# A change to a kernel

A Trainium2 kernel in raw Bass. Each change is traced through the code before it is run; then its result is given, and at the end why.

## The inputs

From the reference program:

~~~python
kernel_name = 'mk_gnn_resnorm_d4_gnn_r8_0bbd6f'
~~~

The reference program's inputs, by name, type and shape:

~~~text
x: float32 [12500, 128]
src: int32 [200000]
dst: int32 [200000]
L0_gnn_W1_l: float32 [128, 128]
L0_gnn_b1: float32 [128]
L0_gnn_W1_r: float32 [128, 128]
L0_gnn_W2_l: float32 [128, 128]
L0_gnn_b2: float32 [128]
L0_gnn_W2_r: float32 [128, 128]
L1_gnn_eps: float32 [1]
L1_gnn_W1: float32 [128, 128]
L1_gnn_b1: float32 [128]
L1_gnn_g1: float32 [128]
L1_gnn_beta1: float32 [128]
L1_gnn_W2: float32 [128, 128]
L1_gnn_b2: float32 [128]
L1_gnn_g2: float32 [128]
L1_gnn_beta2: float32 [128]
L2_gnn_W: float32 [128, 256]
L2_gnn_b: float32 [128]
L3_gnn_W: float32 [128, 128]
L3_gnn_a: float32 [1, 256]
~~~

## The kernel

This version passes the check below. Parts that the changes do not touch are left out, as marked.

~~~python
import concourse.bass as bass
from concourse import mybir
from contextlib import ExitStack
P = 128
D = 128
N_NODES = 12500
N_EDGES = 200000
J = 8
CHUNK = P * J
CHUNKS = -(-N_EDGES // CHUNK)
EDGES = CHUNKS * CHUNK
COLS = CHUNKS * J
BLOCKS = -(-N_NODES // P)
NODES = BLOCKS * P
PAD_NODE = NODES - 1
STEPS = 3 * BLOCKS + 1
EMPTY = STEPS - (CHUNKS + BLOCKS - 1)
ACC_BLOCKS = BLOCKS + EMPTY
TURNS = CHUNKS - 1
RING = 4
LAPS = CHUNKS // RING
ROW = D + 2
G = 2
GROUPS = BLOCKS // G
W = G * P
LOT = 7
LOTS = BLOCKS // LOT
DST_SHIFT = 14
BLOCK_SHIFT = 7
BIG = 3.0e38
LN_EPS = 1e-5
BN_EPS = 1e-5
# ... lines 33 to 39 stand in the diff
    def __init__(self, engine, sem):
        self.engine, self.sem, self.n, self.offset = engine, sem, 0, 0
    def up(self, instruction):
        self.n += 1
        instruction.then_inc(self.sem, 1)
    def done(self):
        self.engine.wait_ge(self.sem, self.offset + self.n)
    def link(self, instruction):
        self.up(instruction)
        self.done()
    def enter(self, i, per):
        self.at, self.per, self.offset = self.n, per, i * per
    def leave(self, times):
        assert self.n - self.at == self.per, (self.n - self.at, self.per)
        self.n = self.at + self.per * times
        self.offset = 0
def gnn(nc, A, out):
    fp32, bf16, i32 = mybir.dt.float32, mybir.dt.bfloat16, mybir.dt.int32
    ALU, ACT = mybir.AluOpType, mybir.ActivationFunctionType
    ds = bass.ds
    with ExitStack() as ctx:
        def sb(name, shape, dt=fp32):
            return ctx.enter_context(nc.sbuf_tensor(name, shape, dt))
        def sem(name):
            return ctx.enter_context(nc.semaphore(name))
        def dram(name, shape, dt=fp32):
            return nc.dram_tensor(name, shape, dt, kind="Internal").ap()
        h1_rows = dram("h1_rows", (NODES, D))
# ... lines 68 to 72 left out
        place_dram = dram("place_dram", (EDGES,), i32)
        pair_dram = dram("pair_dram", (EDGES,), i32)
        sorted_dram = dram("sorted_dram", (EDGES, 1), i32)
        col_dram = dram("col_dram", (EDGES,), i32)
        p_dram = dram("p_dram", (NODES,))
        acc = sb("acc", [P, ACC_BLOCKS, D + 1])
        X = sb("X", [P, BLOCKS, D])
        Y = sb("Y", [P, ACC_BLOCKS * D])
        key = sb("key", [P, COLS], mybir.dt.int16)
        ring = sb("ring", [P, RING * J, ROW])
        onehot = sb("onehot", [P, 3, J, P])
        work = sb("work", [P, 2, J * P])
# ... lines 85 to 95 left out
        below = sb("below", [P, P])
        ones = sb("ones", [P, P])
        ones_bf = sb("ones_bf", [P, 1], bf16)
        part_i = sb("part_i", [P, 1], i32)
        iota_f = sb("iota_f", [P, STEPS])
        part_f = sb("part_f", [P, 1])
        first_node = sb("first_node", [P, ACC_BLOCKS])
        samp = sb("samp", [P, 2], i32)
        sampf = sb("sampf", [P, 2])
        srow = sb("srow", [1, CHUNKS], i32)
        chunk_at = sb("chunk_at", [1, 2, STEPS], i32)
        steps_to = sb("steps_to", [1, 2, CHUNKS], i32)
        count = sb("count", [P, BLOCKS])
        offs = sb("offs", [P, BLOCKS])
# ... lines 110 to 119 left out
        ps = ctx.enter_context(nc.psum_tensor("ps", [P, 8, 512], fp32))
        Yn = Y[:, 0:NODES].rearrange("p (b f) -> p b f", f=D)
        acc_flat = acc[:, :, :].rearrange("p b f -> p (b f)")
        acc_z = acc[:, 0:BLOCKS, 0:D]
        acc_wh = acc_flat[:, 0:BLOCKS * ROW].rearrange("p (b r) -> p b r", r=ROW)
# ... lines 125 to 140 stand in the diff
        lot_b = hot[:, 1, 0:LOT * D].rearrange("p (b f) -> p b f", f=D)
        lot_c = hot[:, 2, 0:LOT * D].rearrange("p (b f) -> p b f", f=D)
# ... lines 143 to 158 stand in the diff
            sqrt_in sqrt_out settled normed x1_out gin_ready rows_turned rows_copied scanned back_turned
            back_copied pick_ready scores_ready weights_ready p_ready
            p_turned p_row p_out p_loaded wa_mm wa_ready h_ready e_ready out_stored
            """.split()}
        idx_here, gathered, scattered, place_here, row_stored = (
# ... lines 164 to 167 left out
        fed, turned, copied, mixed, used, stored = (
            {n: sem(f"{w}_{n}") for n in ("sage1", "sage2", "gin1", "gin2", "gin3", "edge", "gat")}
# ... lines 170 to 174 left out
        def settle(engine):
            engine.sem_inc(S["settled"], 1)
        def grouped(engine, body, first=None, last=None):
# ... lines 178 to 185 left out
        def _(sp):
            def load(dst, src, s):
                sp.dma_start(dst, src).then_inc(S[s], 16)
# ... lines 189 to 195 left out
            def announce(q, r, lap):
                sp.wait_ge(gathered[r], 16 * J * (q * LAPS + lap + 1))
# ... lines 198 to 208 left out
            def feed_scatter(q):
                lap0, n = scatter_from[q], SCATTER_AFTER[q]
                for r in range(RING):
                    stage_place(r, lap0 * RING + r)
                with sp.Fori(lap0, lap0 + n - 1) as lap:
                    for r in range(RING):
                        sp.wait_ge(scattered[r], 16 * J * (lap + 1))
                        settle(sp)
                        stage_place(r, (lap + 1) * RING + r)
                for r in range(RING):
                    sp.wait_ge(scattered[r], 16 * J * (lap0 + n))
            first_idx(SAGE1)
            dst = A["dst_before"][1:EDGES + 1]
            firsts = dst.rearrange("(c e) -> c e", e=CHUNK)
# ... lines 223 to 241 left out
            load(X[:, :, :], A["x"].rearrange("(b p) f -> p b f", p=P), "consts_loaded")
            sp.wait_ge(S["pair_ready"], 1)
            load(by_chunk(pair_dram), as_chunks(raw_key), "pair_out")
            sp.wait_ge(S["starts_ready"], 1)
# ... lines 246 to 276 stand in the diff
                             ).then_inc(starts_here[a], 16)
            def store_max(r, c):
                sp.dma_start(max_rows.rearrange("(c p j) f -> c p j f", p=P, j=J)[ds(c, 1), :, :, :]
                             .rearrange("o p j f -> p (o j) f"),
                             ring[:, r * J:(r + 1) * J, 0:D]).then_inc(row_stored[r], 16)
            def edge_chunk(c, lap, r, first=False, refill=True):
# ... lines 283 to 285 left out
                if not first or r >= 1:
                    sp.wait_ge(S["scanned"], c)
                    settle(sp)
                if refill or r < RING - 1:
                    load_starts((r + 1) % 2, c + 1)
                if not first or r >= 2:
# ... lines 292 to 297 stand in the diff
            with sp.Fori(1, LAPS - 1) as lap:
                for r in range(RING):
                    edge_chunk(lap * RING + r, lap, r)
            for r in range(RING):
                edge_chunk(CHUNKS - RING + r, LAPS - 1, r, refill=False)
# ... lines 303 to 308 stand in the diff
            load(p_dram.rearrange("(b p) -> b p", p=P), lot_a.rearrange("p b f -> p (b f)")[0:BLOCKS, 0:P], "p_out")
            sp.wait_ge(S["p_out"], 16)
            load(Y[:, 0:NODES], p_dram.partition_broadcast(P), "p_loaded")
            feed_gathers(GAT)
            full = N_NODES // P
            with sp.Fori(0, LOTS - 1) as m:
                sp.wait_ge(S["normed"], LOTS + m + 1)
# ... lines 316 to 319 left out
            sp.wait_ge(S["normed"], 2 * LOTS)
# ... lines 321 to 323 left out
            sp.dma_start(out[full * P:N_NODES, :], X[0:N_NODES - full * P, full, :]).then_inc(S["out_stored"], 16)
            sp.wait_ge(S["out_stored"], 16 * (LOTS + 1))
        @block.gpsimd
        def _(pool):
            pool.iota(iota_i[:, :], [[1, STEPS]], base=0, channel_multiplier=0).then_inc(S["iotas"], 1)
            pool.iota(part_i[:, :], [[1, 1]], base=0, channel_multiplier=1).then_inc(S["iotas"], 1)
            def gather_chunk(q, r):
                cols = ROW if q == GAT else D
                for j in range(J):
                    pool.indirect_dma_start(
                        ring[:, r * J + j, 0:cols], None, table[q],
                        bass.IndirectOffsetOnAxis(idx_ring[:, r, j:j + 1], 0)).then_inc(gathered[r], 16)
            def gathers(q):
# ... lines 337 to 342 stand in the diff
                        if q == EDGE:
                            pool.wait_ge(row_stored[r], 16 * lap)
                        else:
                            side = int(q == GAT)
                            n = pool.value_load(steps_to[0:1, side, ds((lap - 1) * RING + r, 1)],
                                                min_val=1, max_val=STEPS)
                            pool.wait_ge(S["steps_done"], n + WALKS_BEFORE[q] * STEPS)
                        pool.sem_inc(S["pool_turn"], 1)
                        gather_chunk(q, r)
            def scatters(q):
                with pool.Fori(scatter_from[q], scatter_from[q] + SCATTER_AFTER[q]) as lap:
                    for r in range(RING):
                        pool.wait_ge(place_here[r], 32 * (lap + 1))
                        pool.sem_inc(S["pool_turn"], 1)
                        for j in range(J):
# ... lines 358 to 365 stand in the diff
            pool.wait_ge(S["x1_out"], 16 * LOTS)
            gathers(GIN)
            scatters(GIN)
            pool.wait_ge(stored["edge"], 16 * GROUPS)
            gathers(EDGE)
            for r in range(RING):
                pool.wait_ge(row_stored[r], 16 * LAPS)
            with pool.Fori(0, LOTS // 2) as i:
                for half in range(2):
                    pool.wait_ge(S["pick_ready"], 2 * i + half + 1)
                    pool.sem_inc(S["pool_turn"], 1)
                    for b in range(LOT):
                        pool.indirect_dma_start(
# ... lines 379 to 386 stand in the diff
            def mm(o, lhsT, rhs, start=True, stop=True):
                return nc.tensor.matmul(o, lhsT, rhs, start=start, stop=stop)
            def turn(o, a):
                return nc.tensor.transpose(o, a, ident[:, :])
            def path_sum(done):
# ... lines 392 to 404 stand in the diff
                                  .rearrange("p o f -> p (o f)"),
# ... lines 406 to 414 stand in the diff
                    mix_of(g - 1, 1 - half)
                grouped(pe, both, first=turn_of, last=mix_of)
            def bank(which, half):
                return ps[:, which + half, :]
            def turn_sage(n):
                def f(g, half):
                    pe.wait_ge(fed[n], g + 1)
                    o = bank(TURN_BANK, half)
                    for i in range(2 * G):
                        last = turn(o[:, i * P:(i + 1) * P], fed_b[:, half, i, :])
                    last.then_inc(turned[n], 1)
                return f
            def mix_sage(n, layer):
                def f(g, half):
                    pe.wait_ge(copied[n], g + 1)
                    o = bank(MIX_BANK, half)
                    for i in range(G):
                        at = o[:, i * D:(i + 1) * D]
                        mm(at, ones[0:1, :], sage_bias[0:1, layer, :], stop=False)
                        mm(at, turned_b[:, half, i, :], wts[f"l{layer + 1}"][:, :], start=False, stop=False)
                        last = mm(at, turned_b[:, half, G + i, :], wts[f"r{layer + 1}"][:, :], start=False)
                    last.then_inc(mixed[n], 1)
                return f
            def turn_nodes(n):
                def f(g, half):
                    pe.wait_ge(fed[n], g + 1)
                    for i in range(G):
                        last = turn(bank(TURN_BANK, half)[:, i * P:(i + 1) * P], fed_b[:, half, i, :])
                    last.then_inc(turned[n], 1)
# ... lines 444 to 450 left out
            def mix_nodes(n, w, w_own, bias=None):
                def f(g, half):
                    pe.wait_ge(copied[n], g + 1)
                    pe.wait_ge(used[n], g + 1)
# ... lines 455 to 457 left out
                    for i in range(G):
                        at = bank(OWN_BANK, half)[:, i * D:i * D + own]
                        if bias is not None:
                            mm(at, ones[0:1, :], bias, stop=False)
                        last = mm(at, turned_b[:, half, i, :], w_own, start=bias is None)
                    last.then_inc(mixed[n], 1)
                return f
            pe.wait_ge(S["ready_consts"], 1)
            pe.wait_ge(S["tabled"], 1)
            path_sum(S["tables_mm"])
# ... lines 468 to 477 stand in the diff
            walk(SAGE2)
            dense("sage2", turn_sage("sage2"), mix_sage("sage2", 1))
            walk(GIN)
            dense("gin1", turn_nodes("gin1"), mix_gin("gin1", wts["g1"]))
            grouped(pe, mix_gin("gin2", wts["g2"]))
            def turn_back(g, half):
                pe.wait_ge(copied["gin3"], g + 1)
                for i in range(G):
                    last = turn(bank(MIX_BANK, half)[:, i * P:(i + 1) * P], turned_b[:, half, i, :])
# ... lines 487 to 495 stand in the diff
                    last = turn(ps[:, 2 * (r % 2) + j // 4, (j % 4) * P:(j % 4 + 1) * P],
                                ring[:, r * J + j, 0:D])
                last.then_inc(S["rows_turned"], 1)
            def back_turn(c, r):
                pe.wait_ge(S["scanned"], c + 1)
                for j in range(J):
# ... lines 502 to 507 stand in the diff
                back_turn(r - 1, r - 1)
            with pe.Fori(1, LAPS) as lap:
                for r in range(RING):
                    rows_turn(lap * RING + r, r)
# ... lines 512 to 517 stand in the diff
        @block.scalar
        def _(act):
            chain = Tally(act, S["act_chain"])
# ... lines 521 to 526 left out
            def copy_turned(n, width):
                def f(g, half):
                    act.wait_ge(turned[n], g + 1)
                    nc.scalar.copy(turned_b[:, half, 0:width, :].rearrange("p q n -> p (q n)"),
                                   ps[:, TURN_BANK + half, 0:width * P]).then_inc(copied[n], 1)
# ... lines 532 to 537 left out
            def store_group(n, rows, src, cols):
                act.dma_start(rows.rearrange("(g b p) f -> g p b f", p=P, b=G)[ds(cols, 1), :, :, :]
                              .rearrange("o p b f -> p (o b) f"), src).then_inc(stored[n], 16)
            def use_sage1(g, half):
                act.wait_ge(mixed["sage1"], g + 1)
                to = acc[:, ds(g * G, G), 0:D]
                nc.scalar.activation(to, ps[:, MIX_BANK + half, 0:W].rearrange("p (i f) -> p i f", i=G),
                                     ACT.Relu).then_inc(used["sage1"], 1)
                act.wait_ge(used["sage1"], g + 1)
# ... lines 547 to 607 left out
            def use_gat(g, half):
                act.wait_ge(mixed["gat"], g + 1)
                frm = ps[:, MIX_BANK + half, :].rearrange("p (i f) -> p i f", i=G)
                chain.up(nc.scalar.copy(acc_wh[:, ds(g * G, G), 0:D], frm[:, :, 0:D]))
# ... lines 612 to 625 stand in the diff
            root()
        @block.vector
        def _(dve):
            v = nc.vector
            chain = Tally(dve, S["dve_chain"])
            up, link = chain.up, chain.link
            roots = [0]
            def wide(t, n):
                return t.unsqueeze(2).to_broadcast([P, t.shape[1], n])
            def path_tables(side, mask, tabled, mm_done):
                for a, n in ((0, P), (1, TURNS - P)):
                    if mask:
                        up(v.tensor_scalar(samp[0:n, a:a + 1], samp[0:n, a:a + 1], mask, BLOCK_SHIFT,
                                           ALU.bitwise_and, ALU.logical_shift_right))
                    else:
                        up(v.tensor_scalar(samp[0:n, a:a + 1], samp[0:n, a:a + 1], BLOCK_SHIFT, None,
                                           ALU.logical_shift_right))
                if mask:
                    link(v.tensor_scalar(srow[:, 0:TURNS], srow[:, 0:TURNS], mask, BLOCK_SHIFT,
                                         ALU.bitwise_and, ALU.logical_shift_right))
                else:
                    link(v.tensor_scalar(srow[:, 0:TURNS], srow[:, 0:TURNS], BLOCK_SHIFT, None,
                                         ALU.logical_shift_right))
                up(v.scalar_tensor_tensor(out=sampf[:, 0:1], in0=samp[:, 0:1], scalar=0.0, in1=part_f[:, :],
                                          op0=ALU.add, op1=ALU.add))
                up(v.scalar_tensor_tensor(out=sampf[0:TURNS - P, 1:2], in0=samp[0:TURNS - P, 1:2],
                                          scalar=float(P), in1=part_f[0:TURNS - P, :], op0=ALU.add, op1=ALU.add))
                link(v.scalar_tensor_tensor(out=steps_to[:, side, 0:TURNS], in0=srow[:, 0:TURNS], scalar=1.0,
                                            in1=iota_f[0:1, 0:TURNS], op0=ALU.add, op1=ALU.add))
                up(v.tensor_scalar(before[:, 0, :], iota_f[:, :], sampf[:, 0:1], None, ALU.is_gt))
                v.tensor_scalar(before[0:TURNS - P, 1, :], iota_f[0:TURNS - P, :], sampf[0:TURNS - P, 1:2],
                                None, ALU.is_gt).then_inc(tabled, 1)
                dve.wait_ge(mm_done, 1)
                v.tensor_copy(chunk_at[:, side, :], ps[0:1, SIDE_BANK, 0:STEPS]).then_inc(tabled, 1)
                dve.wait_ge(tabled, 2)
            def one_hot(side, k, buf):
                c = dve.value_load(chunk_at[0:1, side, ds(k, 1)], min_val=0, max_val=CHUNKS - 1)
                b = (k - c).with_bounds(min_val=0, max_val=ACC_BLOCKS - 1)
                ins = v.scalar_tensor_tensor(
                    out=onehot[:, buf, :, :], in0=wide(key[:, ds(c * J, J)], P), scalar=first_node[:, ds(b, 1)],
                    in1=iota_f[:, 0:P].unsqueeze(1).to_broadcast([P, J, P]), op0=ALU.subtract, op1=ALU.is_equal)
                return c, b, ins
            def add_step(q, k, buf):
                side, base = int(q == GAT), WALKS_BEFORE[q] * STEPS
                c = dve.value_load(chunk_at[0:1, side, ds(k, 1)], min_val=0, max_val=CHUNKS - 1)
                b = (k - c).with_bounds(min_val=0, max_val=ACC_BLOCKS - 1)
                to = acc[:, ds(b, 1), :].rearrange("p o f -> p (o f)")
                dve.wait_ge(S["acc_done"], k + (base + WALKS_BEFORE[q] + 1))
                dve.wait_ge(S["steps_done"], k + (base + 1))
# ... lines 675 to 706 stand in the diff
                                         ring[:, ds((c & (RING - 1)) * J, J), D + 1], ALU.add))
                    v.scalar_tensor_tensor(out=score[:, a, :], in0=score[:, a, :], scalar=LRELU_SLOPE,
                                           in1=score[:, a, :], op0=ALU.mult, op1=ALU.max
# ... lines 710 to 721 stand in the diff
                    for n in range(2, 8):
                        step(6 * i + n, n)
                    chain.leave((STEPS - 7) // 6)
# ... lines 725 to 731 stand in the diff
                settle(dve)
                for i in range(n):
                    up(v.bn_stats(lstat[:, i, :], at(i)))
# ... lines 735 to 740 left out
            def norm_scale():
                chain.done()
                v.tensor_scalar(rstd[:, :], mv[:, :, 1], LN_EPS, None, ALU.add).then_inc(S["sqrt_in"], 1)
# ... lines 744 to 746 left out
            def norm_block(b, to=None):
                at = X[:, ds(b, 1), :].rearrange("p o f -> p (o f)")
                return v.tensor_scalar(at if to is None else to, at, mv[:, ds(b, 1), 0:1].rearrange("p o t -> p (o t)"),
                                       rstd[:, ds(b, 1)], ALU.subtract, ALU.mult)
            def norm_lots():
                with dve.Fori(0, LOTS) as m:
                    for i in range(LOT):
                        last = norm_block(m * LOT + i)
                    last.then_inc(S["normed"], 1)
            def norm_groups(n, out_of):
                norm_scale()
                def make(g, half):
                    for i in range(G):
                        last = norm_block(g * G + i, fed_b[:, half, i, :])
# ... lines 761 to 792 left out
            dve.wait_ge(S["iotas"], 2)
# ... lines 794 to 801 left out
            up(v.tensor_scalar(ident[:, :], iota_f[:, 0:P], part_f[:, :], None, ALU.is_equal))
            chain.done()
            dve.wait_ge(S["keys_loaded"], 16 * 7)
# ... lines 805 to 817 stand in the diff
            up(v.tensor_scalar(eps1[:, :], eps1[:, :], 1.0, None, ALU.add))
# ... lines 819 to 827 stand in the diff
            dve.wait_ge(S["degrees_ready"], 1)
# ... lines 829 to 858 stand in the diff
                                            op0=ALU.max, op1=ALU.add))
                norm_stats(lambda i: X[:, ds(g * G + i, 1), :].rearrange("p o f -> p (o f)"), G, g * G)
            sage2_feed = feed("sage2", lambda g, half: mean(g, half, Yn))
# ... lines 862 to 868 stand in the diff
            walk(GIN)
            def gin_in(g, half):
# ... lines 871 to 877 left out
            def gin_out(n, layer):
                def f(g, half):
                    dve.wait_ge(mixed[n], g + 1)
                    ins = v.tensor_scalar(Y[:, ds(g * W, W)], ps[:, MIX_BANK + half, 0:W],
                                          vecs[:, 3 * layer:3 * layer + 1], None, ALU.add)
                    ins.then_inc(used[n], 1)
                    dve.wait_ge(used[n], g + (1 if n == "gin1" else 2))
# ... lines 885 to 887 left out
            def gin_scale(layer):
                chain.done()
                link(v.bn_aggr(bn[:, layer, 0:2], stats[:, :, :].rearrange("p g t -> p (g t)")))
                v.tensor_scalar(bn[:, layer, 1:2], bn[:, layer, 1:2], BN_EPS, None, ALU.add).then_inc(S["sqrt_in"], 1)
# ... lines 892 to 896 left out
                v.tensor_tensor(bn[:, layer, 3:4], vecs[:, 3 * layer + 2:3 * layer + 3], bn[:, layer, 3:4],
                                ALU.subtract).then_inc(S["gin_ready"], 1)
# ... lines 899 to 903 left out
            dve.sem_inc(used["gin2"], 1)
# ... lines 905 to 913 left out
            dve.sem_inc(used["gin3"], 1)
            def gin3_out(g, half):
                dve.wait_ge(mixed["gin3"], g + 1)
                v.tensor_tensor(x_group(g), x_group(g), mix_out(half), ALU.add).then_inc(used["gin3"], 1)
                dve.wait_ge(used["gin3"], g + 2)
# ... lines 919 to 921 left out
            dve.sem_inc(used["edge"], 1)
            def edge_own(g, half):
# ... lines 924 to 934 stand in the diff
                if not first:
                    dve.wait_ge(S["scanned"], c)
# ... lines 937 to 939 left out
                v.tensor_tensor_scan(out=maxT[:, a, :], data0=starts_b[:, a, :], data1=rowsT[:, a, :],
                                     initial=-BIG if first else maxT[:, 1 - a, J * P - 1:J * P],
# ... lines 942 to 961 left out
            dve.wait_ge(S["back_copied"], CHUNKS)
            pick(0, 0)
            with dve.Fori(0, LOTS // 2 - 1) as i:
# ... lines 965 to 968 left out
                edge_out(2 * i + 1, 1, i)
                chain.leave(LOTS // 2 - 1)
# ... lines 971 to 983 stand in the diff
            dve.wait_ge(S["p_turned"], 1)
            v.tensor_copy(lot_a.rearrange("p b f -> p (b f)")[0:BLOCKS, 0:P], ps[0:BLOCKS, SIDE_BANK, 0:P]
                          ).then_inc(S["p_row"], 1)
            dve.wait_ge(S["p_loaded"], 16)
            dve.wait_ge(stored["gat"], 16 * GROUPS)
# ... lines 989 to 1038 left out
~~~

## The check

Each version is built for the chip and then run in the instruction-level simulator with its race detector on. The run must end, and the outputs must be finite and agree with the reference within bounds. A version can fail by a data race, a semaphore race, a deadlock, NaN or inf, wrong values, a read of memory that it has not written, or a refusal by the build. The simulator fills memory that was never written with NaN and refuses most reads of bytes that still belong to an earlier tile. The race detector takes semaphore waits and drains, with what follows from them, as order. Queue order serves between TensorE's matmuls and transposes, except in the row-tile case below; on another engine it does not order a compute instruction's write after an earlier compute instruction's read, whatever the distance. It also counts as data races, when nothing orders them, two engines on one PSUM bank and 32-partition quadrant, reads included; two matmuls from different row tiles of one tiling mode into one bank and quadrant; and two Pool instructions in which different Q7 cores both read or both write the same 16 partitions, the cores being counted from each operand's start partition. A wait on an engine's compute instruction covers its earlier compute instructions. Most reads of SBUF or PSUM bytes last written under another tensor's name are refused, padding included.

## Change 1, to the kernel above

~~~diff
--- before.py
+++ after.py
@@ -33,7 +33,7 @@
 LRELU_SLOPE = 0.2
 SAGE1, SAGE2, GIN, EDGE, GAT = range(5)
 WALKS_BEFORE = {SAGE1: 0, SAGE2: 1, GIN: 2, GAT: 3}
-SCATTER_AFTER = {SAGE2: 12, GIN: LAPS - 12}
+SCATTER_AFTER = {SAGE1: 3, SAGE2: 13, GIN: 30, EDGE: 3}
 assert CHUNKS % RING == 0 and BLOCKS % G == 0 and GROUPS % 2 == 1 and EMPTY >= 0
 assert NODES <= 1 << DST_SHIFT and 1 << BLOCK_SHIFT == P
 class Tally:
@@ -125,16 +125,18 @@
         iota_i = acc_flat[:, 0:STEPS].bitcast(i32)
         wts["at"] = Y[:, NODES:NODES + D]
         scan_b = mv[:, :, :].rearrange("p b t -> p (b t)")[:, 0:BLOCKS]
-        words = acc_flat[:, 0:COLS].bitcast(i32)
-        words_dst = acc_flat[:, COLS:2 * COLS].bitcast(i32)
-        words_src = acc_flat[:, 2 * COLS:3 * COLS].bitcast(i32)
+        hot = onehot[:, :, :, :].rearrange("p a j n -> p a (j n)")
+        ring_flat = ring[:, :, :].rearrange("p a r -> p (a r)")
+        FREE = 2 * J * ROW
+        words = ring_flat[:, FREE:FREE + COLS].bitcast(i32)
+        words_dst = ring_flat[:, 0:COLS].bitcast(i32)
+        words_src = onehot[:, :, :, :].rearrange("p a j n -> p (a j n)")[:, 0:COLS].bitcast(i32)
         work4 = work[:, :, :].rearrange("p a (q f) -> p a q f", f=P)
         fed_b = work4[:, :, 0:2 * G, :]
         turned_b = work4[:, :, 2 * G:4 * G, :]
-        hot = onehot[:, :, :, :].rearrange("p a j n -> p a (j n)")
         rowsT = hot[:, 0:2, :]
         products = work[:, 0, :].rearrange("p (j n) -> p j n", n=P)
-        score = work[:, 1, 0:2 * J].rearrange("p (a j) -> p a j", j=J)
+        score = work[:, 1, 0:3 * J].rearrange("p (a j) -> p a j", j=J)
         maxT = work[:, :, :]
         starts_b = hot[:, 2, :].bitcast(bf16).rearrange("p (a n) -> p a n", a=2)
         lot_a = hot[:, 0, 0:LOT * D].rearrange("p (b f) -> p b f", f=D)
@@ -143,16 +145,18 @@
         stats = hot[:, 2, 0:GROUPS * 6].rearrange("p (g t) -> p g t", t=6)
         before = work[:, 0, 0:STEPS].bitcast(bf16).rearrange("p (a k) -> p a k", a=2)
         SORT = NODES - 4 * COLS
-        bucket, mine, rank, place = (Y[:, SORT + i * COLS:SORT + (i + 1) * COLS] for i in range(4))
+        spare, place, place_i, _ = (Y[:, SORT + i * COLS:SORT + (i + 1) * COLS] for i in range(4))
+        bucket, mine = spare.bitcast(bf16)[:, 0:COLS], spare.bitcast(bf16)[:, COLS:2 * COLS]
+        is_start = Y[:, SORT + 3 * COLS:SORT + 4 * COLS]
         raw_dst, raw_prev, raw_src, raw_key = (Y[:, i * COLS:(i + 1) * COLS].bitcast(i32) for i in range(4))
-        HALF = SORT // D
+        rank = ps[:, 3:7, :].rearrange("p a n -> p (a n)")[:, 0:COLS]
         OWN_BANK, TURN_BANK, MIX_BANK, SIDE_BANK = 0, 3, 5, 7
         def by_chunk(v):
             return v.rearrange("(c p j) -> p c j", p=P, j=J)
         def as_chunks(v):
             return v.rearrange("p (c j) -> p c j", j=J)
         S = {n: sem(n) for n in """
-            consts_loaded keys_loaded iotas ready_consts counted_mm tables_mm tabled src_tables_mm
+            consts_loaded keys_loaded iotas ready_consts counted counted_mm tables_mm tabled src_tables_mm
             src_tabled chunks_here onehot_ready steps_done acc_done dve_chain act_chain pool_turn
             degrees_ready last_mm last_ready place_ready place_out starts_ready starts_out
             pair_ready pair_out h1_loaded acc_clear words_loaded words_ready col_out src_loaded
@@ -246,31 +250,21 @@
             load(starts_dram.rearrange("(p t) -> p t", p=P),
                  Y[:, COLS:COLS + COLS // 2].bitcast(bf16), "starts_out")
             feed_gathers(SAGE1)
+            sp.wait_ge(S["place_ready"], 1)
+            load(by_chunk(place_dram), as_chunks(place_i.bitcast(i32)), "place_out")
+            sp.wait_ge(S["pair_out"], 16)
+            sp.wait_ge(S["starts_out"], 16)
+            sp.wait_ge(S["place_out"], 16)
+            feed_scatter(SAGE1)
             first_idx(SAGE2)
             sp.wait_ge(stored["sage1"], 16 * GROUPS)
-            sp.wait_ge(S["pair_out"], 16)
-            sp.wait_ge(S["starts_out"], 16)
-            h1_view = h1_rows.rearrange("(b p) f -> p b f", p=P)
-            load(Yn[:, 0:HALF, :], h1_view[:, 0:HALF, :], "h1_loaded")
+            load(Yn[:, :, :], h1_rows.rearrange("(b p) f -> p b f", p=P), "h1_loaded")
             feed_gathers(SAGE2)
-            sp.wait_ge(S["place_ready"], 1)
-            load(by_chunk(place_dram), as_chunks(rank.bitcast(i32)), "place_out")
-            sp.wait_ge(S["place_out"], 16)
-            load(Yn[:, HALF:BLOCKS, :], h1_view[:, HALF:BLOCKS, :], "h1_loaded")
             feed_scatter(SAGE2)
             first_idx(GIN)
             feed_gathers(GIN)
             feed_scatter(GIN)
             first_idx(EDGE)
-            sp.wait_ge(stored["edge"], 16 * GROUPS)
-            load(as_chunks(words), by_chunk(sorted_dram.rearrange("e o -> (e o)")), "words_loaded")
-            firsts = sorted_dram.rearrange("(c e) o -> c (e o)", e=CHUNK)
-            with nc.allow_non_contiguous_dma(reason="one word per chunk"):
-                load(samp[:, 0:1], firsts[1:P + 1, 0:1], "words_loaded")
-                load(samp[0:TURNS - P, 1:2], firsts[P + 1:CHUNKS, 0:1], "words_loaded")
-                load(srow[0:1, 0:TURNS], firsts[1:CHUNKS, 0:1].rearrange("c o -> o c"), "words_loaded")
-            sp.wait_ge(S["words_ready"], 1)
-            load(by_chunk(col_dram), as_chunks(words_dst), "col_out")
             def load_starts(a, c):
                 sp.dma_start(starts_b[:, a, :], starts_dram.rearrange("(c e) -> c e", e=CHUNK)
                              [ds(c, 1), :].rearrange("o e -> (o e)").partition_broadcast(P)
@@ -292,6 +286,7 @@
                     sp.wait_ge(S["back_copied"], c - 1)
                     settle(sp)
                     store_max((r - 2) % RING, c - 2)
+            sp.wait_ge(used["edge"], 1)
             load_starts(0, 0)
             for r in range(RING):
                 edge_chunk(r, 0, r, first=True)
@@ -303,6 +298,17 @@
             for c in (CHUNKS - 2, CHUNKS - 1):
                 sp.wait_ge(S["back_copied"], c + 1)
                 store_max(c % RING, c)
+            for r in range(RING):
+                sp.wait_ge(row_stored[r], 16 * LAPS)
+            feed_scatter(EDGE)
+            load(as_chunks(words), by_chunk(sorted_dram.rearrange("e o -> (e o)")), "words_loaded")
+            firsts = sorted_dram.rearrange("(c e) o -> c (e o)", e=CHUNK)
+            with nc.allow_non_contiguous_dma(reason="one word per chunk"):
+                load(samp[:, 0:1], firsts[1:P + 1, 0:1], "words_loaded")
+                load(samp[0:TURNS - P, 1:2], firsts[P + 1:CHUNKS, 0:1], "words_loaded")
+                load(srow[0:1, 0:TURNS], firsts[1:CHUNKS, 0:1].rearrange("c o -> o c"), "words_loaded")
+            sp.wait_ge(S["words_ready"], 1)
+            load(by_chunk(col_dram), as_chunks(words_dst), "col_out")
             sp.wait_ge(S["col_out"], 16)
             first_idx(GAT)
             sp.wait_ge(S["p_row"], 1)
@@ -337,6 +343,8 @@
                 for r in range(RING):
                     pool.wait_ge(idx_here[r], 16 * (q * LAPS + 1))
                     gather_chunk(q, r)
+                if q != EDGE:
+                    pool.wait_ge(S["src_tabled" if q == GAT else "tabled"], 2)
                 with pool.Fori(1, LAPS) as lap:
                     for r in range(RING):
                         pool.wait_ge(idx_here[r], 16 * (q * LAPS + lap + 1))
@@ -358,8 +366,8 @@
                             pool.indirect_dma_start(
                                 sorted_dram, bass.IndirectOffsetOnAxis(idx_ring[:, r, j:j + 1], 0),
                                 pair_ring[:, r, j:j + 1], None).then_inc(scattered[r], 16)
-            pool.wait_ge(S["tabled"], 2)
             gathers(SAGE1)
+            scatters(SAGE1)
             pool.wait_ge(stored["sage1"], 16 * GROUPS)
             gathers(SAGE2)
             scatters(SAGE2)
@@ -379,8 +387,8 @@
                             ring[:, half * J + b, 0:D], None, max_rows,
                             bass.IndirectOffsetOnAxis(pick_idx[:, half, b:b + 1], 0)
                         ).then_inc(picked[half], 16)
+            scatters(EDGE)
             pool.wait_ge(stored["gat"], 16 * GROUPS)
-            pool.wait_ge(S["src_tabled"], 2)
             gathers(GAT)
         @block.tensor
         def _(pe):
@@ -392,13 +400,16 @@
                 mm(ps[0:1, SIDE_BANK, 0:STEPS], ones_bf[:, :], before[:, 0, :], stop=False)
                 mm(ps[0:1, SIDE_BANK, 0:STEPS], ones_bf[0:TURNS - P, :], before[0:TURNS - P, 1, :],
                    start=False).then_inc(done, 1)
-            def walk(q):
+            def walk(q, between=None):
                 side = int(q == GAT)
                 base = WALKS_BEFORE[q] * STEPS
                 def step(k, buf):
                     c = pe.value_load(chunk_at[0:1, side, ds(k, 1)], min_val=0, max_val=CHUNKS - 1)
                     pe.wait_ge(S["chunks_here"], c + (q * CHUNKS + 1))
-                    pe.wait_ge(S["onehot_ready"], k + (base + 1))
+                    if q == GAT:
+                        pe.wait_ge(S["weights_ready"], k + 1)
+                    else:
+                        pe.wait_ge(S["onehot_ready"], k + (base + 1))
                     for j in range(J):
                         last = mm(ps[:, buf, 0:D + 1], onehot[:, buf, j, :],
                                   ring[:, ds((c & (RING - 1)) * J + j, 1), 0:D + 1]
@@ -406,9 +417,12 @@
                                   start=j == 0, stop=j == J - 1)
                     last.then_inc(S["steps_done"], 1)
                 step(0, 0)
-                with pe.Fori(0, BLOCKS) as i:
-                    for n in (1, 2, 3):
-                        step(3 * i + n, n % 3)
+                for start, turns in ((0, BLOCKS // 2), (BLOCKS // 2, BLOCKS // 2)) if between else ((0, BLOCKS),):
+                    if start:
+                        between()
+                    with pe.Fori(0, turns) as i:
+                        for n in (1, 2, 3):
+                            step(3 * i + (3 * start + n), n % 3)
             def dense(n, turn_of, mix_of):
                 def both(g, half):
                     turn_of(g, half)
@@ -468,10 +482,12 @@
             pe.wait_ge(S["consts_loaded"], 16 * 16)
             mm(ps[:, SIDE_BANK - 1, 0:2], wts["at"][:, :], a_cols[:, :]).then_inc(S["wa_mm"], 1)
             pe.wait_ge(S["tabled"], 2)
-            walk(SAGE1)
+            def sum_counts():
+                pe.wait_ge(S["counted"], 1)
+                mm(ps[:, SIDE_BANK, 0:BLOCKS], below[:, :], count[:, :])
+                mm(ps[:, SIDE_BANK, P:P + BLOCKS], ones[:, :], count[:, :]).then_inc(S["counted_mm"], 1)
+            walk(SAGE1, sum_counts)
             pe.wait_ge(S["degrees_ready"], 1)
-            mm(ps[:, SIDE_BANK, 0:BLOCKS], below[:, :], count[:, :])
-            mm(ps[:, SIDE_BANK, P:P + BLOCKS], ones[:, :], count[:, :])
             mm(ps[:, SIDE_BANK, 2 * P:2 * P + BLOCKS], below[:, :], deg[:, :])
             mm(ps[:, SIDE_BANK, 3 * P:3 * P + BLOCKS], ones[:, :], deg[:, :]).then_inc(S["counted_mm"], 1)
             dense("sage1", turn_sage("sage1"), mix_sage("sage1", 0))
@@ -487,9 +503,6 @@
                 last.then_inc(mixed["gin3"], 1)
             grouped(pe, turn_back)
             dense("edge", turn_nodes("edge"), mix_nodes("edge", w_edge[:, 0:D], w_edge[:, D:2 * D], edge_bias[:, :]))
-            pe.wait_ge(S["src_tabled"], 1)
-            path_sum(S["src_tables_mm"])
-            pe.wait_ge(S["src_tabled"], 2)
             def rows_turn(c, r):
                 pe.wait_ge(S["chunks_here"], c + (EDGE * CHUNKS + 1))
                 for j in range(J):
@@ -502,6 +515,7 @@
                     last = turn(ps[:, 4 + 2 * (r % 2) + j // 4, (j % 4) * P:(j % 4 + 1) * P],
                                 maxT[:, r % 2, :].rearrange("f (p j) -> f j p", j=J)[:, j, :])
                 last.then_inc(S["back_turned"], 1)
+            pe.wait_ge(used["edge"], GROUPS + 1)
             rows_turn(0, 0)
             for r in range(1, RING):
                 rows_turn(r, r)
@@ -512,6 +526,9 @@
                     back_turn(lap * RING + r - 1, (r - 1) % RING)
             back_turn(CHUNKS - 1, RING - 1)
             dense("gat", turn_nodes("gat"), mix_nodes("gat", w_gat[:, :], w_gat[:, D:D + 1]))
+            pe.wait_ge(S["src_tabled"], 1)
+            path_sum(S["src_tables_mm"])
+            pe.wait_ge(S["src_tabled"], 2)
             pe.wait_ge(S["p_ready"], 1)
             turn(ps[0:BLOCKS, SIDE_BANK, 0:P], inv[:, :]).then_inc(S["p_turned"], 1)
             walk(GAT)
@@ -612,14 +629,19 @@
                 chain.link(nc.scalar.copy(acc_wh[:, ds(g * G, G), D + 1:D + 2], frm[:, :, D + 1:D + 2]))
                 store_group("gat", wh_rows, acc_wh[:, ds(g * G, G), :], g)
             looped_dense(copy_turned("gat", G), use_gat, 2)
-            def weigh(k, a):
+            def weigh(k, n):
                 act.wait_ge(S["scores_ready"], k + 1)
-                nc.scalar.activation(score[:, a, :], score[:, a, :], ACT.Exp, scale=-1.0
-                                     ).then_inc(S["weights_ready"], 1)
+                chain.link(nc.scalar.activation(score[:, n % 3, :], score[:, n % 3, :], ACT.Exp, scale=-1.0))
+                for j in range(J):
+                    at = onehot[:, n % 3, j, :]
+                    last = nc.scalar.mul(at, at, score[:, n % 3, j:j + 1])
+                last.then_inc(S["weights_ready"], 1)
             weigh(0, 0)
             with act.Fori(0, BLOCKS // 2) as i:
+                chain.enter(i, 6)
                 for n in range(1, 7):
-                    weigh(6 * i + n, n % 2)
+                    weigh(6 * i + n, n)
+                chain.leave(BLOCKS // 2)
             with act.Fori(0, LOTS) as m:
                 act.wait_ge(S["h_ready"], m + 1)
                 nc.scalar.activation(lot_b, lot_b, ACT.Exp).then_inc(S["e_ready"], 1)
@@ -675,32 +697,34 @@
                 v.tensor_tensor(to, to, ps[:, buf, 0:D + 1], ALU.add).then_inc(S["acc_done"], 1)
             def clear_acc():
                 v.memset(acc[:, :, :], 0.0).then_inc(S["acc_done"], 1)
-            def walk(q, hook=None, per=0):
+            def walk(q, hooks=((BLOCKS, None, 0),), between=None):
                 clear_acc()
                 _, _, ins = one_hot(0, 0, 0)
                 ins.then_inc(S["onehot_ready"], 1)
-                with dve.Fori(0, BLOCKS) as i:
-                    chain.enter(i, per)
-                    for n in (1, 2, 3):
-                        k = 3 * i + n
-                        _, _, ins = one_hot(0, k, n % 3)
-                        ins.then_inc(S["onehot_ready"], 1)
-                        add_step(q, k - 1, (n - 1) % 3)
-                    if hook:
-                        hook(i)
-                    chain.leave(BLOCKS)
+                start = 0
+                for turns, hook, per in hooks:
+                    if start:
+                        between()
+                    with dve.Fori(0, turns) as i:
+                        chain.enter(i, per)
+                        for n in (1, 2, 3):
+                            k = 3 * i + (3 * start + n)
+                            _, _, ins = one_hot(0, k, n % 3)
+                            ins.then_inc(S["onehot_ready"], 1)
+                            add_step(q, k - 1, (n - 1) % 3)
+                        if hook:
+                            hook(i)
+                        chain.leave(turns)
+                    start += turns
                 add_step(q, STEPS - 1, (STEPS - 1) % 3)
                 dve.wait_ge(S["acc_done"], (WALKS_BEFORE[q] + 1) * (STEPS + 1))
             def walk_gat():
                 def step(k, n, first=0):
-                    a, buf = n % 2, n % 3
+                    a = buf = n % 3
                     c, b, ins = one_hot(1, k, buf)
                     link(ins)
-                    up(v.tensor_tensor(products, onehot[:, buf, :, :],
-                                       Y[:, ds(b * P, P)].unsqueeze(1).to_broadcast([P, J, P]), ALU.mult))
-                    if first != 2:
-                        weight(k - 1, (n - 1) % 3, (n - 1) % 2)
-                    chain.done()
+                    link(v.tensor_tensor(products, onehot[:, buf, :, :],
+                                         Y[:, ds(b * P, P)].unsqueeze(1).to_broadcast([P, J, P]), ALU.mult))
                     link(v.tensor_reduce(score[:, a, :], products, mybir.AxisListType.X, ALU.add))
                     dve.wait_ge(S["chunks_here"], c + (GAT * CHUNKS + 1))
                     link(v.tensor_tensor(score[:, a, :], score[:, a, :],
@@ -710,12 +734,8 @@
                                            ).then_inc(S["scores_ready"], 1)
                     if not first:
                         add_step(GAT, k - 2, (n - 2) % 3)
-                def weight(k, buf, a):
-                    dve.wait_ge(S["weights_ready"], k + 1)
-                    v.tensor_tensor(onehot[:, buf, :, :], onehot[:, buf, :, :], wide(score[:, a, :], P),
-                                    ALU.mult).then_inc(S["onehot_ready"], 1)
                 clear_acc()
-                step(0, 0, first=2)
+                step(0, 0, first=1)
                 step(1, 1, first=1)
                 with dve.Fori(0, (STEPS - 7) // 6) as i:
                     chain.enter(i, 6 * 4)
@@ -725,7 +745,6 @@
                 for k in range(6 * ((STEPS - 7) // 6) + 2, STEPS):
                     step(k, k % 6)
                 add_step(GAT, STEPS - 2, (STEPS - 2) % 3)
-                weight(STEPS - 1, (STEPS - 1) % 3, (STEPS - 1) % 2)
                 add_step(GAT, STEPS - 1, (STEPS - 1) % 3)
                 dve.wait_ge(S["acc_done"], 4 * (STEPS + 1))
             def norm_stats(at, n, first_block):
@@ -805,13 +824,14 @@
             up(v.tensor_copy(key[:, :], raw_key))
             dve.sem_inc(S["ready_consts"], 1)
             path_tables(0, 0, S["tabled"], S["tables_mm"])
-            up(v.tensor_scalar(place.bitcast(i32), raw_src, BLOCK_SHIFT, None, ALU.logical_shift_right))
+            up(v.tensor_scalar(place_i.bitcast(i32), raw_src, BLOCK_SHIFT, None, ALU.logical_shift_right))
             link(v.tensor_scalar(raw_key, raw_key, DST_SHIFT, None, ALU.logical_shift_left))
-            up(v.tensor_copy(bucket, place.bitcast(i32)))
+            up(v.tensor_copy(bucket, place_i.bitcast(i32)))
+            up(v.memset(place, 0.0))
             v.tensor_tensor(raw_key, raw_key, raw_src, ALU.bitwise_or).then_inc(S["pair_ready"], 1)
-            link(v.tensor_tensor(mine, raw_dst, raw_prev, ALU.is_equal))
-            link(v.tensor_scalar(mine, mine, 2.0, -1.0, ALU.mult, ALU.add))
-            v.tensor_scalar(Y[:, COLS:COLS + COLS // 2].bitcast(bf16), mine, BIG, None, ALU.mult
+            link(v.tensor_tensor(is_start, raw_dst, raw_prev, ALU.is_equal))
+            link(v.tensor_scalar(is_start, is_start, 2.0, -1.0, ALU.mult, ALU.add))
+            v.tensor_scalar(Y[:, COLS:COLS + COLS // 2].bitcast(bf16), is_start, BIG, None, ALU.mult
                             ).then_inc(S["starts_ready"], 1)
             dve.wait_ge(S["consts_loaded"], 16 * 16)
             up(v.tensor_tensor(w_edge[:, D:2 * D], w_edge[:, D:2 * D], w_edge[:, 0:D], ALU.subtract))
@@ -819,9 +839,31 @@
             dve.wait_ge(S["wa_mm"], 1)
             link(v.tensor_copy(w_gat[:, D:D + 2], ps[:, SIDE_BANK - 1, 0:2]))
             def count_bucket(h):
-                up(v.tensor_scalar(mine, bucket, iota_f[:, ds(h, 1)], 0.0, ALU.is_equal, ALU.add,
+                link(v.tensor_scalar(mine, bucket, iota_f[:, ds(h, 1)], 0.0, ALU.is_equal, ALU.add,
                                    accum_out=count[:, ds(h, 1)]))
-            walk(SAGE1, count_bucket, 1)
+            def count_two(i):
+                count_bucket(2 * i)
+                count_bucket(2 * i + 1)
+            def bucket_starts():
+                dve.sem_inc(S["counted"], 1)
+                dve.wait_ge(S["counted_mm"], 1)
+                link(v.tensor_copy(offs[:, :], side[:, P:P + BLOCKS]))
+                link(v.tensor_tensor_scan(out=count[:, :], data0=offs[:, :], data1=offs[:, :], initial=0.0,
+                                          op0=ALU.add, op1=ALU.max))
+                link(v.tensor_tensor(offs[:, :], count[:, :], offs[:, :], ALU.subtract))
+                link(v.tensor_tensor(offs[:, :], offs[:, :], side[:, 0:BLOCKS], ALU.add))
+            def rank_bucket(h):
+                link(v.tensor_scalar(mine, bucket, iota_f[:, ds(h, 1)], None, ALU.is_equal))
+                link(v.tensor_tensor_scan(out=rank, data0=mine, data1=mine, initial=offs[:, ds(h, 1)],
+                                          op0=ALU.add, op1=ALU.max))
+                settle(dve)
+                link(v.copy_predicated(place, mine.bitcast(mybir.dt.int16), rank))
+            def rank_two(i):
+                rank_bucket(2 * i)
+                rank_bucket(2 * i + 1)
+            side = ps[:, SIDE_BANK, :]
+            walk(SAGE1, ((BLOCKS // 2, count_two, 2), (BLOCKS // 2, rank_two, 6)), bucket_starts)
+            v.tensor_scalar(place_i.bitcast(i32), place, -1.0, None, ALU.add).then_inc(S["place_ready"], 1)
             link(v.tensor_copy(deg[:, :], acc[:, 0:BLOCKS, D]))
             up(v.tensor_scalar(inv[:, :], deg[:, :], 1.0, None, ALU.max))
             v.tensor_scalar(lone[:, :], deg[:, :], 1.0, None, ALU.min).then_inc(S["degrees_ready"], 1)
@@ -829,30 +871,17 @@
             link(v.reciprocal(inv[:, :], inv[:, :]))
             link(v.tensor_scalar(lone[:, :], lone[:, :], -1.0, 1.0, ALU.mult, ALU.add))
             grouped(dve, feed("sage1", lambda g, half: mean(g, half, X)))
-            dve.wait_ge(S["counted_mm"], 1)
-            side = ps[:, SIDE_BANK, :]
-            up(v.tensor_copy(offs[:, :], side[:, P:P + BLOCKS]))
+            dve.wait_ge(S["counted_mm"], 2)
             link(v.tensor_copy(scan_b[:, :], side[:, 3 * P:3 * P + BLOCKS]))
-            up(v.tensor_tensor_scan(out=count[:, :], data0=offs[:, :], data1=offs[:, :], initial=0.0,
-                                    op0=ALU.add, op1=ALU.max))
             link(v.tensor_tensor_scan(out=rstd[:, :], data0=scan_b[:, :], data1=scan_b[:, :], initial=0.0,
                                       op0=ALU.add, op1=ALU.max))
-            up(v.tensor_tensor(offs[:, :], count[:, :], offs[:, :], ALU.subtract))
             link(v.tensor_tensor(scan_b[:, :], rstd[:, :], scan_b[:, :], ALU.subtract))
-            up(v.tensor_tensor(offs[:, :], offs[:, :], side[:, 0:BLOCKS], ALU.add))
             link(v.tensor_tensor(scan_b[:, :], scan_b[:, :], side[:, 2 * P:2 * P + BLOCKS], ALU.add))
             link(v.scalar_tensor_tensor(out=scan_b[:, :], in0=scan_b[:, :], scalar=-1.0, in1=deg[:, :],
                                         op0=ALU.add, op1=ALU.add))
             link(v.tensor_scalar(last_i[:, :], scan_b[:, :], 0.0, None, ALU.max))
             dve.wait_ge(stored["sage1"], 16 * GROUPS)
-            def rank_bucket(h):
-                link(v.tensor_scalar(mine, bucket, iota_f[:, ds(h, 1)], None, ALU.is_equal))
-                link(v.tensor_tensor_scan(out=rank, data0=mine, data1=mine, initial=offs[:, ds(h, 1)],
-                                          op0=ALU.add, op1=ALU.max))
-                settle(dve)
-                up(v.copy_predicated(place, mine.bitcast(i32), rank))
-            walk(SAGE2, rank_bucket, 3)
-            v.tensor_scalar(rank.bitcast(i32), place, -1.0, None, ALU.add).then_inc(S["place_ready"], 1)
+            walk(SAGE2)
             def sage2_out(g, half):
                 dve.wait_ge(mixed["sage2"], g + 1)
                 link(v.scalar_tensor_tensor(out=x_group(g), in0=mix_out(half), scalar=0.0, in1=x_group(g),
@@ -862,7 +891,7 @@
             def sage2_both(g, half):
                 sage2_feed(g, half)
                 sage2_out(g - 1, 1 - half)
-            dve.wait_ge(S["h1_loaded"], 32)
+            dve.wait_ge(S["h1_loaded"], 16)
             chained_groups(sage2_both, 2 + 2 * G, first=sage2_feed, last=sage2_out)
             norm_scale()
             norm_lots()
@@ -924,11 +953,6 @@
                 dve.wait_ge(mixed["edge"], g + 1)
                 v.tensor_copy(Yn[:, ds(g * G, G), :], mix_out(half, OWN_BANK)).then_inc(used["edge"], 1)
             norm_groups("edge", edge_own)
-            dve.wait_ge(S["words_loaded"], 16 * 4)
-            up(v.tensor_scalar(words_src, words, (1 << DST_SHIFT) - 1, None, ALU.bitwise_and))
-            v.tensor_scalar(words_dst, words, DST_SHIFT, None, ALU.logical_shift_right).then_inc(S["words_ready"], 1)
-            path_tables(1, (1 << DST_SHIFT) - 1, S["src_tabled"], S["src_tables_mm"])
-            link(v.tensor_copy(key[:, :], words_src))
             def scan_max(c, r, lap, first=False):
                 a = r % 2
                 dve.wait_ge(starts_here[a], 16 * (2 * lap + r // 2 + 1))
@@ -971,13 +995,17 @@
             pick(LOTS - 1, 1)
             edge_out(LOTS - 2, 0, LOTS // 2 - 1)
             edge_out(LOTS - 1, 1, LOTS // 2 - 1)
-            dve.wait_ge(S["col_out"], 16)
             up(v.memset(acc_wh[:, :, D:D + 1], 1.0))
             dve.sem_inc(used["gat"], 1)
             def gat_own(g, half):
                 dve.wait_ge(mixed["gat"], g + 1)
                 v.tensor_copy(inv[:, ds(g * G, G)], mix_out(half, OWN_BANK)[:, :, 0]).then_inc(used["gat"], 1)
             norm_groups("gat", gat_own)
+            dve.wait_ge(S["words_loaded"], 16 * 4)
+            up(v.tensor_scalar(words_src, words, (1 << DST_SHIFT) - 1, None, ALU.bitwise_and))
+            v.tensor_scalar(words_dst, words, DST_SHIFT, None, ALU.logical_shift_right).then_inc(S["words_ready"], 1)
+            path_tables(1, (1 << DST_SHIFT) - 1, S["src_tabled"], S["src_tables_mm"])
+            link(v.tensor_copy(key[:, :], words_src))
             dve.wait_ge(used["gat"], GROUPS + 1)
             up(v.memset(Y[:, NODES:ACC_BLOCKS * D], 0.0))
             dve.sem_inc(S["p_ready"], 1)
~~~

### Trace

1. Hunks in order.
- SCATTER_AFTER becomes 3/13/30/3 laps for SAGE1, SAGE2, GIN and EDGE.
- words and words_dst move to `ring`, and words_src to `onehot`. `score` grows to 3*J. bucket and mine become bf16 halves of `spare`. place_i and is_start are new in Y. rank moves to PSUM banks 3..6. Semaphore `counted` is new.
- SP: place_out moves after SAGE1 with its scatter. h1_loaded is one load. The words block moves after the EDGE stores. `sp.wait_ge(used["edge"], 1)` is new.
- Pool: the `tabled` waits move inside `gathers`; scatters(SAGE1) and scatters(EDGE) are added.
- PE: walk is split by `between`, GAT waits for weights_ready, and the src path_sum moves after dense gat.
- ACT: weigh multiplies onehot by the weights.
- DVE: count in the first half of SAGE1, rank in the second; weight() is gone; the words block is moved.

2. Constants: CHUNKS 196, COLS 1568, BLOCKS 98, NODES 12544, STEPS 295, LAPS 49, GROUPS 49. The laps sum to 3+13+30+3 = 49. `scatter_from` is built in left-out lines; whether it covers the new keys cannot be read here.

3. Y layout: SORT = 12544-6272 = 6272. spare is 6272..7840, place ends at 9408, place_i at 10976, is_start at 12544. The four raw arrays occupy 0..6272. Nothing overlaps. `bucket` is copied from place_i after a link. Bucket values are below 98, exact in bf16. `place` is memset before any predicated copy.

4. Does the split walk number its steps properly? The first half has i = 0..48 and k = 1..147. The second has start = 49, so k = 148 at its first trip and 3*48+147+3 = 294 at its last. Since 3*start is a multiple of 3, `n % 3` is still k%3. PE uses the same formula. Tally: count_two makes 2 links (per=2), rank_two 6 (per=6); times is 49 in both. Buckets 0..97 are covered twice, once to count and once to rank.

5. Can `between` deadlock? PE stops after step 147 for `counted` 1. DVE leaves its first loop after add_step 146, which needs only step 146. It then does `dve.sem_inc(S["counted"], 1)`, the counts being linked, and waits for counted_mm 1. PE sums into bank 7 and increments. Neither needs step 148. The second counted_mm increment follows degrees_ready, which follows DVE's linked reads of `side`, so waits for 1 and 2 cannot be confused.

6. Bank sharing: rank covers 1568 fp32, so banks 3, 4, 5 and 32 columns of 6. During the walk PE writes banks 0..2 and 7. Bank 6 held wa_mm, whose read is linked before the walk. Dense sage1 writes bank 3 only after degrees_ready, which follows the linked copy_predicated. The scan has two SBUF inputs, and the predicated copy takes one tensor from PSUM; the rule of at most one PSUM tensor input holds. The scan writes 4-byte elements. Whether the builder accepts an int16 mask beside fp32 data is not settled by the Trainium skill.

7. Ranking arithmetic: offs becomes the exclusive scan of column totals plus the `below` sum. The state is max(state+mine, mine), so it equals offs plus the running count. Minus 1 at the end yields the place, stored as i32. count is overwritten only after counted_mm, when PE has read it.

8. Is Y free for the h1 load? SP waits for place_out, pair_out and starts_out, then for stored["sage1"]. bucket and mine are last read in walk(SAGE1), before place_ready. DVE's 32 becomes 16, matching one load.

9. Pool lap 0 of SAGE1 now runs before `tabled`. It reads no steps_to; the wait for 2 stands before the first value_load. For GAT the first gathers need idx_here, loaded after `sp.wait_ge(S["col_out"], 16)`, so words and words_dst in ring are finished by then.

10. EDGE start: starts_b is hot slot 2, shared with stats. `used["edge"]` 1 is raised by a sequencer instruction, which would not itself cover engine work. The last read of stats shown is bn_aggr under `link` in gin_scale, so DVE has observed it long before. rows_turn writes banks 0..3; bank 0/1 readers are closed by `used["edge"], GROUPS + 1`. Back turns in banks 4..7 follow gathers that waited for stored["edge"], which follows ACT's use of banks 5 and 6.

11. Moved words: words spans ring elements 2080..3648. The picks reach at most 15*130+128 = 2078, so they are disjoint. SP waits for row_stored on all four slots, and the EDGE scatter comes after the picks. words_dst (0..1568) is written by DVE after edge_out and after norm_scale's chain.done. words_src overlies lot_a and lot_b, which edge_out has finished with; key is copied under link before one_hot reuses it.

12. `before` is work[:,0,0:295] and overlaps fed_b half 0, read by PE for g=48. gat_own(48) waits for mixed["gat"] 49, and a wait covers PE's earlier instructions. Bank 7 is read into chunk_at before src_tabled 2, and the p transpose comes after it. DVE's dropped col_out wait guarded words in acc, which no longer live there; the edge stores from acc are ordered through the gathers and the scans.

13. Cycle check: words_loaded needs scatters(EDGE), which needs the picks, which need DVE's pick_ready; all precede DVE's wait. Pool waits for stored["gat"] only after scattering. PE waits for src_tabled after dense gat. No cycle appears.

14. GAT step k: one_hot, products, reduce and add are 4 links, matching 6*4. scores_ready(k) lets ACT take Exp under link (6 per trip), then eight muls in place. DVE's reads of onehot are linked first. PE waits for weights_ready k+1. Counts: ACT gives 1+49*6 = 295; DVE gives 2+48*6+5 = 295.

15. Could step k overwrite ps[k%3] while add_step(k-3) reads it? add_step(k-3) is issued in step k-1. ACT's wait on scores_ready(k), a later DVE instruction, covers it, and PE inherits that. For onehot and score slot reuse, add_step(k-3) waits for steps_done of k-3 before one_hot(k), and that PE step followed ACT's muls. Closed both ways.

16. Is the ACT multiply legal? ACTIVATE takes a [128,1] pointer scale, and score is fp32. A same-engine scale read of a fresh result would be stale without a wait; `chain.link` supplies it.

17. No fault is found. The riskiest new access is ACT's in-place scaling of onehot beside PE's reads, closed by `pe.wait_ge(S["weights_ready"], k + 1)`. The int16 mask and the unseen scatter_from leave doubt about the build. The forecast is a pass.

Verdict before the run: it passes the check (chance of passing: 73 in 100).

### Result

The version passed the check.

## Why change 1 passed

A near version failed with a data race:

~~~text
RaceCondition: Single-core race (core 0)
WRITE(onehot) without proper synchronization with prior op READ(onehot) which is PE instruction #8052, but this WRITE is only synchronized with PE instructions through #8011. The current op is SDMA packets on HWDGE queue of SP (qSPDynamicHW) engines 0,1,2,3,4,5,6,7,8,9,10,11,12,13,14,15 (#987 on engine 0).
Prior Instruction I-4095 :  PE Matmult out=[dt.float32@ps_set+1024:[[4096, 128], [1, 129]]] in=[dt.float32@ring_set:R[PE_tmp_4093][[4160, 128], [1, 129]], dt.float32@onehot_set+2048:[[3072, 128], [1, 128]]] start_tensor_calc=True stop_tensor_calc=False tile_size=(128, 128) tile_position=(0, 0) 
[cut]
~~~

From that version to this one:

~~~diff
--- before.py
+++ after.py
@@ -137,5 +137,5 @@
         rowsT = hot[:, 0:2, :]
         products = work[:, 0, :].rearrange("p (j n) -> p j n", n=P)
-        score = work[:, 1, 0:2 * J].rearrange("p (a j) -> p a j", j=J)
+        score = work[:, 1, 0:3 * J].rearrange("p (a j) -> p a j", j=J)
         maxT = work[:, :, :]
         starts_b = hot[:, 2, :].bitcast(bf16).rearrange("p (a n) -> p a n", a=2)
@@ -287,4 +287,5 @@
                     settle(sp)
                     store_max((r - 2) % RING, c - 2)
+            sp.wait_ge(used["edge"], 1)
             load_starts(0, 0)
             for r in range(RING):
@@ -515,4 +516,5 @@
                                 maxT[:, r % 2, :].rearrange("f (p j) -> f j p", j=J)[:, j, :])
                 last.then_inc(S["back_turned"], 1)
+            pe.wait_ge(used["edge"], GROUPS + 1)
             rows_turn(0, 0)
             for r in range(1, RING):
@@ -630,8 +632,8 @@
             def weigh(k, n):
                 act.wait_ge(S["scores_ready"], k + 1)
-                chain.link(nc.scalar.activation(score[:, n % 2, :], score[:, n % 2, :], ACT.Exp, scale=-1.0))
+                chain.link(nc.scalar.activation(score[:, n % 3, :], score[:, n % 3, :], ACT.Exp, scale=-1.0))
                 for j in range(J):
                     at = onehot[:, n % 3, j, :]
-                    last = nc.scalar.mul(at, at, score[:, n % 2, j:j + 1])
+                    last = nc.scalar.mul(at, at, score[:, n % 3, j:j + 1])
                 last.then_inc(S["weights_ready"], 1)
             weigh(0, 0)
@@ -719,5 +721,5 @@
             def walk_gat():
                 def step(k, n, first=0):
-                    a, buf = n % 2, n % 3
+                    a = buf = n % 3
                     c, b, ins = one_hot(1, k, buf)
                     link(ins)
~~~

The weakest place is the first EDGE load. `load_starts(0, 0)` makes an SP DMA write `starts_b`, a bitcast of `hot[:, 2, :]`, which is one-hot buffer 2 of the walks.

The change removed from that point `sp.wait_ge(stored["edge"], 16 * GROUPS)` and the `words_ready` wait. These had put SP behind the dense edge phase, and so behind the walks.

Now `sp.wait_ge(used["edge"], 1)` puts SP behind the walks. DVE issues `dve.sem_inc(used["edge"], 1)` only after walk(GIN), where every `add_step` waits for `steps_done` of its step. DVE has therefore observed the PE reads before the increment. A bare sequencer increment gives no completion of its own, but here the earlier waits do.

The near version lacked the line. Its message names an SP DMA WRITE(onehot) against PE #8052, synchronized only through #8011. The matmul reads `onehot_set+2048`, buffer 2, and writes `ps_set+1024`, bank 2. It is likely a late step of walk(GIN), since the message does not name the walk.

The deciding rule is in the message: a write needs synchronization with the earlier read. The near version's two-slot `score` is a second hazard by the code: the reduce of step k could overwrite weights that ACT's multiplies of k-2 still read. That was not reached in its run.

On a chip. No chip run of this version is shown, and a pass in the simulator leaves that open.

The trace in hindsight. The forecast was right. Step 10 quoted the right wait but tested it only for `stats`: "starts_b is hot slot 2, shared with stats". It never asked about PE's walk reads of that slot, nor which SP waits the change removed, so the real risk closed only in part. Step 15 did close the reuse of score slots.

Step 11 names a slot too many in "the picks reach at most 15*130+128 = 2078", though as an upper bound it holds. The highest slot is J+6 = 14, so the end is 14*130+128 = 1948, still below 2080.

Steps 2 and 4 to 6 recount correctly. The pass settles the doubts about the unseen `scatter_from` (step 2) and, for the build, the int16 mask (step 6).

To carry over. When a block of DMA work moves elsewhere, list the waits that leave with it and check the next DMA write against every earlier reader of those bytes under all their aliases, including another engine's matmul operands.
